# A change to a kernel

A Trainium2 kernel in Tile for eight cores. Each change is traced through the code before it is run; then its result is given, and at the end why.

## The kernel

This version passes the check below. Lines that stand in the diff are not repeated here, as marked.

~~~python
import math
import concourse.bass as bass
from concourse import mybir
from concourse.libnrt import (
    PhysicalAddress,
    get_dma_mask_from_physical,
    logical_to_physical_core_id,
)
BF = mybir.dt.bfloat16
F32 = mybir.dt.float32
ALU = mybir.AluOpType
ACT = mybir.ActivationFunctionType
AX = mybir.AxisListType
ENG = mybir.EngineType
NB = 4
C = 128
L = 1024
KC = 8
EPS = 1e-5
def input_shard_spec():
    eight = ("core_a", "core_b", "hbm")
    return {"x": (eight, None, None), "ctx_4096": (eight, None, None)}
def kernel(tc, ins, outs):
    nc = tc.nc
    out = outs[0]
    x_d, y_d = ins["x"], ins["ctx_4096"]
    i0 = lambda n: ins["L0_xattn_" + n]
    i1 = lambda n: ins["L1_xattn_" + n]
    col = lambda ap: ap[:].unsqueeze(1)
    from contextlib import ExitStack
    with ExitStack() as es:
        cst = es.enter_context(tc.tile_pool(name="cst", bufs=1))
        wts = es.enter_context(tc.tile_pool(name="wts", bufs=1))
# ... lines 34 to 42 stand in the diff
            nc.sync.dma_start(out=y[b][:], in_=y_d[b, :, :])
        w0 = {}
        for n in ("Wq", "Wk", "Wo", "Wv"):
            w0[n] = cst.tile([C, C], BF, name="l0" + n)
# ... lines 47 to 133 stand in the diff
        wT = cst.tile([128, 3, 128], BF, name="wT")
# ... lines 135 to 334 stand in the diff
            nc.vector.tensor_copy(out=ctxT[b][:], in_=pt2[:])
        SW = 512
        def o_proj(b, cc):
# ... lines 338 to 353 stand in the diff
                root = logical_to_physical_core_id(arm.logical - me, arm.node_id_4, trn_type="TRN2")
                if me == 0:
                    inc = sum(
                        bin(get_dma_mask_from_physical(
                            logical_to_physical_core_id(arm.logical + r, arm.node_id_4, trn_type="TRN2"), root)).count("1")
                        for r in range(1, 8))
                    if b == 0:
                        cc.wait_entry_barrier(synchronizes=[recv[b][:]])
                    cc.wait_inc(cc.sems[b], inc, acquire=[recv[b][:]])
                else:
                    pa = PhysicalAddress.from_phys(root, node_id=arm.node_id_4)
                    cc.remote_dma(recv[b][:, me - 1, :], ob[b][:], remote_sem=cc.sems[b],
                                  pid=pa.pnc, routing_id=pa.rid,
                                  dma_engine_mask=get_dma_mask_from_physical(arm.pa.phys, root))
            for arm in tc.SwitchCoreId([ENG.SP], n=SW):
                if arm.logical % 8 == 0:
                    nc.sync.dma_start(
                        out=out[:, :, :].rearrange("(r b) p h -> b p r h", b=NB)[b][:, 1:8, :],
                        in_=recv[b][:])
        with tc.collective(replica_groups=[list(range(8))], shared_outs=[t[:] for t in recv], sems=NB) as cc:
            q_proj(0)
            attn(0)
            q_proj(1)
            attn(1)
            o_proj(0, cc)
            attn(2)
            o_proj(1, cc)
            attn(3)
            o_proj(2, cc)
            o_proj(3, cc)
~~~

## The check

Each version is built for the chip and then run in the instruction-level simulator with its race detector on. The run must end, and the outputs must be finite and agree with the reference within bounds. A version can fail by a data race, a semaphore race, a deadlock, NaN or inf, wrong values, a read of memory that it has not written, or a refusal by the build. The simulator fills memory that was never written with NaN and refuses most reads of bytes that still belong to an earlier tile. Tile gives a tile its slot at its first write; tiles of one tag take their slots in the order in which the code first writes them, while other ready work may be reordered; a deadlock over slots is found when the kernel is built.

## Change 1, to the kernel above

~~~diff
--- before.py
+++ after.py
@@ -34,9 +34,17 @@
         big = es.enter_context(tc.tile_pool(name="big", bufs=1))
         wk2 = es.enter_context(tc.tile_pool(name="wk2", bufs=2))
         rcv = es.enter_context(tc.tile_pool(name="rcv", bufs=1))
+        drm = es.enter_context(tc.tile_pool(name="drm", bufs=1, space=bass.MemoryType.DRAM))
         psS = es.enter_context(tc.tile_pool(name="psS", bufs=2, space=bass.MemoryType.PSUM))
         psP = es.enter_context(tc.tile_pool(name="psP", bufs=2, space=bass.MemoryType.PSUM))
         psM = es.enter_context(tc.tile_pool(name="psM", bufs=2, space=bass.MemoryType.PSUM))
+        kp = lambda ap: ap[:, :].rearrange("(k p) n -> p k n", p=128)
+        SC0 = 1.0 / math.sqrt(128.0)
+        SC1 = 1.0 / math.sqrt(32.0)
+        idb = cst.tile([128, 128], BF, name="idb")
+        nc.gpsimd.memset(idb[:], 0.0)
+        nc.gpsimd.affine_select(out=idb[:], in_=idb[:], compare_op=ALU.not_equal, fill=1.0,
+                                base=0, pattern=[[-1, 128]], channel_multiplier=1)
         y = [big.tile([C, L], BF, name=f"y{b}") for b in range(NB)]
         x = [big.tile([C, L], BF, name=f"x{b}") for b in range(NB)]
         for b in range(NB):
@@ -47,87 +55,80 @@
             nc.scalar.dma_start(out=w0[n][:], in_=i0(n)[:, :])
         for b in range(NB):
             nc.scalar.dma_start(out=x[b][:], in_=x_d[b, :, :])
-        wk = wts.tile([128, KC, 256], BF, name="wk")
-        wv = wts.tile([128, KC, 256], BF, name="wv")
-        nc.sync.dma_start(out=wk[:], in_=i1("Wk")[:, :].rearrange("(k p) n -> p k n", p=128))
-        nc.sync.dma_start(out=wv[:], in_=i1("Wv")[:, :].rearrange("(k p) n -> p k n", p=128))
-        vb = cst.tile([C, 1], BF, name="vb_bv")
-        vbo = cst.tile([C, 1], BF, name="vb_bo")
-        vbq = cst.tile([1, C], BF, name="vb_bq")
-        vbk = cst.tile([1, C], BF, name="vb_bk")
-        vbq32 = cst.tile([33, C], BF, name="vb_bq32")
+        bk4 = cst.tile([4, C], BF, name="bk4")
+        bq36 = cst.tile([36, C], BF, name="bq36")
+        vb = cst.tile([C, 1], BF, name="vb")
+        vbo = cst.tile([C, 1], BF, name="vbo")
         vgw = cst.tile([C, 1], BF, name="vgw")
         vgb = cst.tile([C, 1], BF, name="vgb")
-        nc.gpsimd.dma_start(out=vbq[:], in_=i0("bq")[:].unsqueeze(0))
-        nc.gpsimd.dma_start(out=vbk[:], in_=i0("bk")[:].unsqueeze(0))
-        nc.gpsimd.dma_start(out=vbq32[32:33, :], in_=i0("bq")[:].unsqueeze(0))
-        nc.gpsimd.dma_start(out=vb[:], in_=col(i0("bv")))
-        nc.gpsimd.dma_start(out=vbo[:], in_=col(i0("bo")))
-        nc.gpsimd.dma_start(out=vgw[:], in_=col(i0("gn_w")))
-        nc.gpsimd.dma_start(out=vgb[:], in_=col(i0("gn_b")))
-        idb = cst.tile([128, 128], BF, name="idb")
-        nc.gpsimd.memset(idb[:], 0.0)
-        nc.gpsimd.affine_select(out=idb[:], in_=idb[:], compare_op=ALU.not_equal, fill=1.0,
-                                base=0, pattern=[[-1, 128]], channel_multiplier=1)
+        gwB = cst.tile([C, C], BF, name="gwB")
+        nc.gpsimd.dma_start(out=bk4[:], in_=i0("bk")[:].unsqueeze(0).to_broadcast([4, C]))
+        nc.gpsimd.dma_start(out=bq36[32:36, :], in_=i0("bq")[:].unsqueeze(0).to_broadcast([4, C]))
         msk = cst.tile([128, 8, 16], BF, name="msk")
         nc.gpsimd.memset(msk[:], 0.0)
         nc.gpsimd.affine_select(out=msk[:], in_=msk[:], compare_op=ALU.is_ge, fill=-1e30,
                                 base=0, pattern=[[-16, 8], [0, 16]], channel_multiplier=1)
         nc.gpsimd.affine_select(out=msk[:], in_=msk[:], compare_op=ALU.is_ge, fill=-1e30,
                                 base=15, pattern=[[16, 8], [0, 16]], channel_multiplier=-1)
-        sel = cst.tile([128, 8, 128], BF, name="sel")
-        nc.vector.memset(sel[:], 0.0)
-        for s in range(4):
-            nc.vector.tensor_copy(
-                out=sel[32 * s : 32 * s + 32, :, :],
-                in_=idb[32 * s : 32 * s + 32, 32 * s : 32 * s + 8].unsqueeze(2).to_broadcast([32, 8, 128]),
-            )
-        onesN = cst.tile([128, 128], F32, name="onesN")
-        nc.vector.memset(onesN[:], 1.0 / (C * L))
-        zer = cst.tile([128, 128], F32, name="zer")
-        nc.vector.memset(zer[:], 0.0)
-        nhalf = cst.tile([128, 1], F32, name="nhalf")
-        nc.vector.memset(nhalf[:], -0.5)
+        nc.gpsimd.dma_start(out=vb[:], in_=col(i0("bv")))
+        nc.gpsimd.dma_start(out=vbo[:], in_=col(i0("bo")))
+        nc.gpsimd.dma_start(out=vgw[:], in_=col(i0("gn_w")))
+        nc.gpsimd.dma_start(out=vgb[:], in_=col(i0("gn_b")))
+        nc.gpsimd.dma_start(out=gwB[:], in_=i0("gn_w")[:].unsqueeze(0).to_broadcast([C, C]))
         akv = cst.tile([128, KC, 32], BF, name="akv")
         aq = cst.tile([128, KC, 32], BF, name="aq")
-        ao = cst.tile([128, KC, 128], BF, name="ao")
+        ao = cst.tile([128, KC, 32], BF, name="ao")
         bkv = cst.tile([128, 512], BF, name="bkv")
         bq = cst.tile([128, 1024], BF, name="bq")
         bo = cst.tile([128, 1024], BF, name="bo")
-        nc.gpsimd.memset(aq[:], 0.0)
-        nc.gpsimd.memset(ao[:], 0.0)
-        nc.gpsimd.memset(bkv[:], 0.0)
-        nc.gpsimd.memset(bq[:], 0.0)
-        nc.gpsimd.memset(bo[:], 0.0)
-        kp = lambda ap: ap[:, :].rearrange("(k p) n -> p k n", p=128)
-        nc.gpsimd.dma_start(out=akv[:, :, 0:16], in_=kp(i1("Ak")))
-        nc.gpsimd.dma_start(out=akv[:, :, 16:32], in_=kp(i1("Av")))
+        yT = big.tile([128, KC, NB, 132], BF, name="yT")
+        xT = big.tile([128, KC, NB, 132], BF, name="xT", tag="xT")
+        S36 = cst.tile([128, 64], F32, name="S36")
+        l36 = cst.tile([36, 128], F32, name="l36")
+        r36 = cst.tile([36, NB, 128], F32, name="r36")
+        Lc = cst.tile([1, 36], BF, name="Lc")
+        nhalf = cst.tile([128, NB], F32, name="nhalf")
+        onesN = cst.tile([128, 128], F32, name="onesN")
+        onesB = cst.tile([128, 128], BF, name="onesB")
+        sel = cst.tile([128, 8, 128], BF, name="sel")
+        v = big.tile([128, NB, 8, 33], BF, name="v")
+        nm = [cst.tile([128, 4, 32], BF, name=f"nm{i}") for i in range(2)]
+        nc.vector.memset(yT[:, :, :, 128:129], 1.0)
+        nc.vector.memset(bkv[:], 0.0)
+        nc.vector.memset(S36[:], 0.0)
+        nc.vector.memset(l36[:], 0.0)
+        nc.vector.memset(r36[:], 0.0)
+        nc.vector.memset(Lc[:], float(L))
+        nc.vector.memset(xT[:, :, :, 128:129], 1.0)
+        nc.vector.memset(onesN[:], 1.0 / (C * L))
+        nc.vector.memset(onesB[:], 1.0)
+        nc.vector.memset(nhalf[:], -0.5)
+        nc.vector.memset(aq[:], 0.0)
+        nc.vector.memset(bq[:], 0.0)
+        nc.vector.memset(ao[:], 0.0)
+        nc.vector.memset(bo[:], 0.0)
+        nc.vector.memset(v[:, :, :, 32:33], 1.0)
+        for i in range(2):
+            nc.vector.memset(nm[i][:], 0.0)
+        nc.vector.memset(sel[:], 0.0)
+        wk = wts.tile([128, KC, 256], BF, name="wk")
+        wv = wts.tile([128, KC, 256], BF, name="wv")
+        nc.sync.dma_start(out=akv[:, :, 0:16], in_=kp(i1("Ak")))
+        nc.sync.dma_start(out=akv[:, :, 16:32], in_=kp(i1("Av")))
+        nc.sync.dma_start(out=wk[:], in_=kp(i1("Wk")))
         for s in range(4):
-            nc.gpsimd.dma_start(out=bkv[32 * s : 32 * s + 16, 0:256], in_=i1("Bk")[:, :])
-            nc.gpsimd.dma_start(out=bkv[32 * s + 16 : 32 * s + 32, 256:512], in_=i1("Bv")[:, :])
+            nc.sync.dma_start(out=bkv[32 * s : 32 * s + 16, 0:256], in_=i1("Bk")[:, :])
+            nc.sync.dma_start(out=bkv[32 * s + 16 : 32 * s + 32, 256:512], in_=i1("Bv")[:, :])
+        nc.sync.dma_start(out=wv[:], in_=kp(i1("Wv")))
+        wq = [wts.tile([128, 2, 1024], BF, name=f"wq{h}") for h in range(4)]
+        wo = [wts.tile([128, 2, 1024], BF, name=f"wo{h}") for h in range(4)]
+        ld = lambda t, n, h: nc.sync.dma_start(
+            out=t[h][:], in_=i1(n)[256 * h : 256 * h + 256, :].rearrange("(k p) n -> p k n", p=128))
+        for h in range(4):
+            ld(wq, "Wq", h)
         nc.gpsimd.dma_start(out=aq[:, :, 0:16], in_=kp(i1("Aq")))
         for s in range(4):
             nc.gpsimd.dma_start(out=bq[32 * s : 32 * s + 16, :], in_=i1("Bq")[:, :])
-        nc.gpsimd.dma_start(out=ao[:, :, 0:16], in_=kp(i1("Ao")))
-        nc.gpsimd.dma_start(out=bo[0:16, :], in_=i1("Bo")[:, :])
-        stage = lambda n: [wts.tile([128, 2, 1024], BF, name=f"{n}{h}", tag=f"stage{h}") for h in range(4)]
-        wqs = stage("wqs")
-        for h in range(4):
-            nc.sync.dma_start(out=wqs[h][:], in_=i1("Wq")[256 * h : 256 * h + 256, :].rearrange("(k p) n -> p k n", p=128))
-        wqp = wts.tile([128, KC, 2, 512], BF, name="wqp")
-        bqp = cst.tile([128, 2, 512], BF, name="bqp")
-        perm = lambda ap: ap.rearrange("p (g j d) -> p j g d", g=4, j=4, d=32)
-        unperm = lambda ap: ap.rearrange("p (j g d) -> p j g d", g=4, j=4, d=32)
-        for hh in range(2):
-            hs = slice(512 * hh, 512 * hh + 512)
-            nc.gpsimd.tensor_copy(out=unperm(bqp[:, hh, :]), in_=perm(bq[:, hs]))
-        for k in range(KC):
-            for hh in range(2):
-                hs = slice(512 * hh, 512 * hh + 512)
-                nc.gpsimd.tensor_copy(out=unperm(wqp[:, k, hh, :]), in_=perm(wqs[k // 2][:, k % 2, hs]))
-        wos = stage("wos")
-        for h in range(4):
-            nc.sync.dma_start(out=wos[h][:], in_=i1("Wo")[256 * h : 256 * h + 256, :].rearrange("(k p) n -> p k n", p=128))
         ptw = psM.tile([128, 3, 128], BF, name="ptw", tag="m")
         for i, n in enumerate(("Wq", "Wk", "Wo")):
             nc.tensor.transpose(ptw[:, i, :], w0[n][:], idb[:])
@@ -135,200 +136,246 @@
         nc.vector.tensor_copy(out=wT[:], in_=ptw[:])
         wqkf = cst.tile([128, 256], F32, name="wqkf")
         nc.scalar.copy(out=wqkf[:], in_=ptw[:, 0:2, :])
-        SC0 = 1.0 / math.sqrt(128.0)
-        R = [cst.tile([128, 128], F32, name=f"R{b}") for b in range(NB)]
-        Cc = [cst.tile([128, 128], F32, name=f"Cc{b}") for b in range(NB)]
-        bql = cst.tile([1, 128], F32, name="bql")
-        nc.vector.tensor_scalar(out=bql[:], in0=vbq[:], scalar1=float(L) * SC0, scalar2=None, op0=ALU.mult)
-        for b in range(NB):
-            nc.gpsimd.memset(R[b][:], 0.0)
-            nc.gpsimd.memset(Cc[b][:], 0.0)
-            nc.vector.tensor_copy(out=R[b][32:33, :], in_=vbq32[32:33, :])
-            nc.vector.tensor_copy(out=Cc[b][0:1, :], in_=vbk[:])
-        yT = big.tile([128, KC, NB * C], BF, name="yT")
-        x1T = big.tile([128, KC, NB * C], BF, name="x1T")
-        cv = cst.tile([128, NB], F32, name="cv")
-        st = cst.tile([128, NB, 2], F32, name="st")
-        o32 = [None] * NB
-        def l0_a(b):
-            s_col = wk2.tile([128, 1], F32, name="s_col")
-            junk = wk2.tile([128, L], BF, name="junk")
-            nc.scalar.activation(out=junk[:], in_=y[b][:], func=ACT.Copy, accum_out=s_col[:])
-            sb = wk2.tile([128, 128], F32, name="sb")
-            nc.scalar.activation(out=sb[:], in_=zer[:], func=ACT.Identity, bias=s_col[:])
+        d4 = lambda p0: idb[p0 : p0 + 4, p0 : p0 + 4].unsqueeze(2).to_broadcast([4, 4, 128])
+        nc.vector.tensor_tensor(out=r36[0:4, :, :], in0=bk4[:].unsqueeze(1).to_broadcast([4, 4, 128]),
+                                in1=d4(0), op=ALU.mult)
+        nc.vector.tensor_copy(out=l36[32:36, :], in_=bq36[32:36, :])
+        def flip(src, dst, b):
             pt = psM.tile([128, KC, 128], BF, name="pt", tag="m")
             for k in range(KC):
-                nc.tensor.transpose(pt[:, k, :], y[b][:, 128 * k : 128 * k + 128], idb[:])
-            nc.vector.tensor_copy(out=yT[:, :, 128 * b : 128 * b + 128], in_=pt[:])
-            pg = psP.tile([128, 512], F32, name="pg", tag="p")
-            for k in range(KC):
-                blk = yT[:, k, 128 * b : 128 * b + 128]
-                nc.tensor.matmul(pg[:, 0:128], lhsT=blk, rhs=blk, start=(k == 0), stop=(k == KC - 1))
-            g = wk2.tile([128, 128], BF, name="g")
-            nc.scalar.copy(out=g[:], in_=pg[:, 0:128])
-            pr = psM.tile([128, 256], F32, name="pr", tag="m")
-            nc.tensor.matmul(pr[:], lhsT=sb[:], rhs=wqkf[:], start=True, stop=True)
-            nc.vector.scalar_tensor_tensor(out=R[b][0:1, :], in0=pr[0:1, 0:128], scalar=SC0, in1=bql[:],
-                                           op0=ALU.mult, op1=ALU.add)
-            nc.scalar.mul(out=Cc[b][32:33, :], in_=pr[32:33, 128:256], mul=SC0)
-            p1 = psM.tile([128, 128], F32, name="p1", tag="m")
-            nc.tensor.matmul(p1[:], lhsT=g[:], rhs=wT[:, 1, :], start=True, stop=True)
-            t1 = wk2.tile([128, 128], BF, name="t1")
-            nc.scalar.mul(out=t1[:], in_=p1[:], mul=SC0)
-            ps = psM.tile([128, 128], F32, name="ps", tag="m")
-            nc.tensor.matmul(ps[:], lhsT=idb[:], rhs=msk[:], start=True, stop=False)
-            nc.tensor.matmul(ps[:], lhsT=R[b][:], rhs=Cc[b][:], start=False, stop=False)
-            nc.tensor.matmul(ps[:], lhsT=wT[:, 0, :], rhs=t1[:], start=False, stop=True)
-            nm0 = wk2.tile([128, 1], F32, name="nm0")
-            nc.vector.tensor_reduce(out=nm0[:], in_=ps[:], axis=AX.X, op=ALU.max, negate=True)
-            a_e = wk2.tile([128, 128], F32, name="a_e")
-            a_s = wk2.tile([128, 1], F32, name="a_s")
-            nc.scalar.activation(out=a_e[:], in_=ps[:], func=ACT.Exp, bias=nm0[:], accum_out=a_s[:])
-            a_r = wk2.tile([128, 1], F32, name="a_r")
-            nc.vector.reciprocal(out=a_r[:], in_=a_s[:])
-            a_n = wk2.tile([128, 128], BF, name="a_n")
-            nc.vector.tensor_scalar(out=a_n[:], in0=a_e[:], scalar1=a_r[:], scalar2=None, op0=ALU.mult)
-            pb = psM.tile([128, 128], F32, name="pb", tag="m")
-            nc.tensor.matmul(pb[:], lhsT=a_n[:], rhs=wT[:, 2, :], start=True, stop=True)
-            b1 = wk2.tile([128, 128], BF, name="b1")
-            nc.scalar.copy(out=b1[:], in_=pb[:])
-            pm = psM.tile([128, 132], F32, name="pm", tag="m")
-            nc.tensor.matmul(pm[:, 0:128], lhsT=w0["Wv"][:], rhs=b1[:], start=True, stop=True)
-            nc.tensor.matmul(pm[:, 128:129], lhsT=b1[:], rhs=vb[:], start=True, stop=True)
-            mt = wk2.tile([128, 128], BF, name="mt")
-            nc.scalar.copy(out=mt[:], in_=pm[:, 0:128])
-            nc.vector.tensor_tensor(out=cv[:, b : b + 1], in0=pm[:, 128:129], in1=vbo[:], op=ALU.add)
-            po = psS.tile([128, 1024], F32, name="po", tag="s")
+                nc.tensor.transpose(pt[:, k, :], src[b][:, 128 * k : 128 * k + 128], idb[:])
+            nc.vector.tensor_copy(out=dst[:, :, b, 0:128], in_=pt[:])
+        def gram(src, pg, b):
+            for k in range(KC):
+                nc.tensor.matmul(pg[:, b // 2, 132 * (b % 2) : 132 * (b % 2) + 129], lhsT=src[:, k, b, 0:128],
+                                 rhs=src[:, k, b, 0:129], start=(k == 0), stop=(k == KC - 1))
+        def parts(pg):
+            w = pg[:, :, 0:264].rearrange("p i (j n) -> p i j n", n=132)
+            return w[:, :, :, 0:128], w[:, :, :, 128:129]
+        four = lambda t: t[:].rearrange("p (i j) n -> p i j n", i=2)
+        pg = psS.tile([128, 2, 512], F32, name="pg", tag="s")
+        for b in range(NB):
+            flip(y, yT, b)
+            gram(yT, pg, b)
+        pgG, pgS = parts(pg)
+        nc.vector.tensor_copy(
+            out=S36[:].rearrange("p (r c) -> p r c", c=32)[:, :, 0:4].rearrange("p r (i j) -> p r i j", i=2),
+            in_=pgS.squeeze(3).unsqueeze(1).to_broadcast([128, 2, 2, 2]))
+        g = cst.tile([128, NB, 128], BF, name="g")
+        nc.scalar.copy(out=four(g), in_=pgG)
+        pr = psM.tile([128, 256], F32, name="pr", tag="m")
+        nc.tensor.matmul(pr[0:36, :], lhsT=S36[:, 0:36], rhs=wqkf[:], start=True, stop=False)
+        nc.tensor.matmul(pr[0:36, 128:256], lhsT=Lc[:], rhs=bk4[0:1, :], start=False, stop=True)
+        p1 = psM.tile([128, NB, 128], F32, name="p1", tag="m")
+        for b in range(NB):
+            nc.tensor.matmul(p1[:, b, :], lhsT=g[:, b, :], rhs=wT[:, 1, :], start=True, stop=True)
+        nc.vector.scalar_tensor_tensor(out=r36[32:36, :, :], in0=pr[32:36, 128:256].unsqueeze(1).to_broadcast([4, 4, 128]),
+                                       scalar=SC0, in1=d4(32), op0=ALU.mult, op1=ALU.mult)
+        nc.vector.tensor_scalar(out=l36[0:4, :], in0=pr[0:4, 0:128], scalar1=SC0, scalar2=None, op0=ALU.mult)
+        t1 = cst.tile([128, NB, 128], BF, name="t1")
+        nc.scalar.mul(out=t1[:], in_=p1[:], mul=SC0)
+        rep = lambda t: t.unsqueeze(1).to_broadcast([128, NB, 128])
+        ps = psM.tile([128, NB, 128], F32, name="ps", tag="m")
+        nc.tensor.matmul(ps[:], lhsT=idb[:], rhs=rep(msk[:].rearrange("p a b -> p (a b)")), start=True, stop=False)
+        nc.tensor.matmul(ps[:], lhsT=l36[:], rhs=r36[:], start=False, stop=False)
+        nc.tensor.matmul(ps[:], lhsT=wT[:, 0, :], rhs=t1[:], start=False, stop=True)
+        nm0 = cst.tile([128, NB], F32, name="nmx")
+        nc.vector.tensor_reduce(out=nm0[:], in_=ps[:], axis=AX.X, op=ALU.max, negate=True)
+        a_e = cst.tile([128, NB, 128], F32, name="a_e")
+        a_s = cst.tile([128, NB], F32, name="a_s")
+        for b in range(NB):
+            nc.scalar.activation(out=a_e[:, b, :], in_=ps[:, b, :], func=ACT.Exp, bias=nm0[:, b : b + 1],
+                                 accum_out=a_s[:, b : b + 1])
+        a_r = cst.tile([128, NB], F32, name="a_r")
+        nc.vector.reciprocal(out=a_r[:], in_=a_s[:])
+        a_n = cst.tile([128, NB, 128], BF, name="a_n")
+        nc.vector.tensor_tensor(out=a_n[:], in0=a_e[:], in1=a_r[:].unsqueeze(2).to_broadcast([128, NB, 128]), op=ALU.mult)
+        pb = psM.tile([128, NB, 128], F32, name="pb", tag="m")
+        for b in range(NB):
+            nc.tensor.matmul(pb[:, b, :], lhsT=a_n[:, b, :], rhs=wT[:, 2, :], start=True, stop=True)
+        b1 = cst.tile([128, NB, 128], BF, name="b1")
+        nc.scalar.copy(out=b1[:], in_=pb[:])
+        pm = psM.tile([128, NB, 128], F32, name="pm", tag="m")
+        nc.tensor.matmul(pm[:], lhsT=idb[:], rhs=rep(idb[:]), start=True, stop=False)
+        nc.tensor.matmul(pm[:], lhsT=w0["Wv"][:], rhs=b1[:], start=False, stop=True)
+        m32 = cst.tile([128, NB, 128], F32, name="m32")
+        nc.scalar.copy(out=m32[:], in_=pm[:])
+        pcv = psM.tile([128, NB], F32, name="pcv", tag="m")
+        for b in range(NB):
+            nc.tensor.matmul(pcv[:, b : b + 1], lhsT=b1[:, b, :], rhs=vb[:], start=True, stop=True)
+        cv2 = cst.tile([128, NB], F32, name="cv2")
+        nc.vector.tensor_tensor(out=cv2[:], in0=pcv[:], in1=vbo[:].to_broadcast([128, NB]), op=ALU.add)
+        pgx = psS.tile([128, 2, 512], F32, name="pgx", tag="s")
+        for b in range(NB):
+            flip(x, xT, b)
+            gram(xT, pgx, b)
+        pxG, pxS = parts(pgx)
+        gx = cst.tile([128, NB, 128], F32, name="gx")
+        nc.scalar.copy(out=four(gx), in_=pxG)
+        sx = cst.tile([128, NB], F32, name="sx")
+        nc.vector.tensor_copy(out=sx[:].rearrange("p (i j) -> p i j", i=2), in_=pxS.squeeze(3))
+        pu0 = psM.tile([128, NB], F32, name="pu0", tag="m")
+        for b in range(NB):
+            nc.tensor.matmul(pu0[:, b : b + 1], lhsT=m32[:, b, :], rhs=sx[:, b : b + 1], start=True, stop=True)
+        pz = psM.tile([128, NB, 128], F32, name="pz", tag="m")
+        for b in range(NB):
+            nc.tensor.matmul(pz[:, b, :], lhsT=gx[:, b, :], rhs=m32[:, b, :], start=True, stop=True)
+        st = cst.tile([128, 2, NB], F32, name="st")
+        sc = cst.tile([128, 2, NB], F32, name="sc")
+        wv2 = cst.tile([128, NB], F32, name="wv2")
+        zj = cst.tile([128, 128], F32, name="zj")
+        nc.vector.tensor_scalar(out=sc[:, 0, :], in0=cv2[:], scalar1=float(L), scalar2=None, op0=ALU.mult)
+        nc.vector.tensor_copy(out=st[:, 0, :], in_=pu0[:])
+        nc.vector.scalar_tensor_tensor(out=wv2[:], in0=st[:, 0, :], scalar=2.0, in1=sc[:, 0, :], op0=ALU.mult, op1=ALU.add)
+        nc.vector.tensor_tensor(out=sc[:, 1, :], in0=wv2[:], in1=cv2[:], op=ALU.mult)
+        for b in range(NB):
+            nc.vector.scalar_tensor_tensor(out=zj[:], in0=pz[:, b, :], scalar=1.0, in1=m32[:, b, :],
+                                           op0=ALU.mult, op1=ALU.mult, accum_out=st[:, 1, b : b + 1])
+        pn = psM.tile([128, 2, NB], F32, name="pn0", tag="m")
+        nc.tensor.matmul(pn[:], lhsT=onesN[:], rhs=sc[:], start=True, stop=False)
+        nc.tensor.matmul(pn[:], lhsT=onesN[:], rhs=st[:], start=False, stop=True)
+        mv = cst.tile([128, 2, NB], F32, name="mv")
+        nc.vector.tensor_copy(out=mv[:], in_=pn[:])
+        m2 = cst.tile([128, NB], F32, name="m2")
+        nc.vector.tensor_tensor(out=m2[:], in0=mv[:, 0, :], in1=mv[:, 0, :], op=ALU.mult)
+        ve = cst.tile([128, NB], F32, name="ve")
+        nc.vector.scalar_tensor_tensor(out=ve[:], in0=mv[:, 1, :], scalar=EPS, in1=m2[:], op0=ALU.add, op1=ALU.subtract)
+        rs = cst.tile([128, NB], F32, name="rs")
+        nc.gpsimd.tensor_tensor(out=rs[:], in0=ve[:], in1=nhalf[:], op=ALU.pow)
+        wp = cst.tile([128, NB, 128], BF, name="wp")
+        for b in range(NB):
+            nc.vector.scalar_tensor_tensor(out=wp[:, b, :], in0=m32[:, b, :], scalar=rs[:, b : b + 1], in1=gwB[:],
+                                           op0=ALU.mult, op1=ALU.mult)
+        dm = cst.tile([128, NB], F32, name="dm")
+        nc.vector.tensor_tensor(out=dm[:], in0=cv2[:], in1=mv[:, 0, :], op=ALU.subtract)
+        dr = cst.tile([128, NB], F32, name="dr")
+        nc.vector.tensor_tensor(out=dr[:], in0=dm[:], in1=rs[:], op=ALU.mult)
+        gbc = cst.tile([128, NB], F32, name="gbc")
+        nc.vector.tensor_tensor(out=dm[:], in0=dr[:], in1=vgw[:].to_broadcast([128, NB]), op=ALU.mult)
+        nc.vector.tensor_tensor(out=gbc[:], in0=dm[:], in1=vgb[:].to_broadcast([128, NB]), op=ALU.add)
+        dg = cst.tile([128, NB, 128], BF, name="dg")
+        for b in range(NB):
+            nc.vector.tensor_scalar(out=dg[:, b, :], in0=idb[:], scalar1=gbc[:, b : b + 1], scalar2=None, op0=ALU.mult)
+        x1T = big.tile([128, KC, NB, 128], BF, name="x1T", tag="xT")
+        for b in range(NB):
+            po = psS.tile([128, KC, 128], F32, name="po", tag="s")
             for h in range(2):
-                nc.tensor.matmul(po[:, 512 * h : 512 * h + 512], lhsT=mt[:],
-                                 rhs=x[b][:, 512 * h : 512 * h + 512], start=True, stop=True)
-            o32[b] = wk2.tile([128, L], F32, name="o32")
-            nc.vector.scalar_tensor_tensor(out=o32[b][:], in0=po[:], scalar=cv[:, b : b + 1], in1=x[b][:],
-                                           op0=ALU.add, op1=ALU.add, accum_out=st[:, b, 0:1])
-            nc.scalar.activation(out=junk[:], in_=o32[b][:], func=ACT.Square, accum_out=st[:, b, 1:2])
-            pn = psM.tile([128, 2], F32, name="pn", tag="m")
-            nc.tensor.matmul(pn[:], lhsT=onesN[:], rhs=st[:, b, :], start=True, stop=True)
-            mv = wk2.tile([128, 2], F32, name="mv")
-            nc.vector.tensor_copy(out=mv[:], in_=pn[:])
-            nv = wk2.tile([128, 1], F32, name="nv")
-            nc.vector.scalar_tensor_tensor(out=nv[:], in0=mv[:, 0:1], scalar=mv[:, 0:1], in1=mv[:, 1:2],
-                                           op0=ALU.mult, op1=ALU.subtract)
-            ve = wk2.tile([128, 1], F32, name="ve")
-            nc.vector.tensor_scalar(out=ve[:], in0=nv[:], scalar1=-1.0, scalar2=EPS, op0=ALU.mult, op1=ALU.add)
-            rs = wk2.tile([128, 1], F32, name="rs")
-            nc.gpsimd.tensor_tensor(out=rs[:], in0=ve[:], in1=nhalf[:], op=ALU.pow)
-            ga = wk2.tile([128, 1], F32, name="ga")
-            nc.vector.tensor_tensor(out=ga[:], in0=rs[:], in1=vgw[:], op=ALU.mult)
-            gb = wk2.tile([128, 1], F32, name="gb")
-            nc.vector.scalar_tensor_tensor(out=gb[:], in0=mv[:, 0:1], scalar=ga[:], in1=vgb[:],
-                                           op0=ALU.mult, op1=ALU.subtract)
-            nc.vector.tensor_scalar(out=x[b][:], in0=o32[b][:], scalar1=ga[:], scalar2=gb[:],
-                                    op0=ALU.mult, op1=ALU.subtract)
-            px = psM.tile([128, KC, 128], BF, name="px", tag="m")
-            for k in range(KC):
-                nc.tensor.transpose(px[:, k, :], x[b][:, 128 * k : 128 * k + 128], idb[:])
-            nc.vector.tensor_copy(out=x1T[:, :, 128 * b : 128 * b + 128], in_=px[:])
-        for b in range(NB):
-            l0_a(b)
-        kT = big.tile([128, 2, NB * C], BF, name="kT")
-        v = big.tile([128, NB, 8, 33], BF, name="v")
-        nc.vector.memset(v[:, :, :, 32:33], 1.0)
+                for k in range(4 * h, 4 * h + 4):
+                    nc.tensor.matmul(po[:, k, :], lhsT=x[b][:, 128 * k : 128 * k + 128], rhs=wp[:, b, :],
+                                     start=(k == 4 * h), stop=False)
+                nc.tensor.matmul(po[:, 4 * h : 4 * h + 4, :], lhsT=onesB[:], rhs=rep(dg[:, b, :]), start=False, stop=True)
+            nc.scalar.copy(out=x1T[:, 0:4, b, :], in_=po[:, 0:4, :])
+            nc.vector.tensor_copy(out=x1T[:, 4:8, b, :], in_=po[:, 4:8, :])
+        kTr = big.tile([128, 2, NB * C], BF, name="kTr")
+        kT = big.tile([128, 8, NB * C], BF, name="kT")
+        kd = drm.tile([128, 2, NB * C], BF, name="kd")
         pu = psP.tile([128, 512], F32, name="pu", tag="p")
         for k in range(KC):
             s = k % 4
-            nc.tensor.matmul(pu[32 * s : 32 * s + 32, :], lhsT=akv[:, k, :], rhs=yT[:, k, :],
+            nc.tensor.matmul(pu[32 * s : 32 * s + 32, :], lhsT=akv[:, k, :], rhs=yT[:, k, :, 0:128],
                              start=(k < 4), stop=(k >= 4))
         ukv = cst.tile([128, 512], BF, name="ukv")
         nc.scalar.mul(out=ukv[:], in_=pu[:], mul=2.0)
         for hh in range(2):
             pk = psP.tile([128, 512], F32, name="pk", tag="p")
             for k in range(KC):
-                nc.tensor.matmul(pk[:], lhsT=wk[:, k, 128 * hh : 128 * hh + 128], rhs=yT[:, k, :],
+                nc.tensor.matmul(pk[:], lhsT=wk[:, k, 128 * hh : 128 * hh + 128], rhs=yT[:, k, :, 0:128],
                                  start=(k == 0), stop=False)
             nc.tensor.matmul(pk[:], lhsT=bkv[:, 128 * hh : 128 * hh + 128], rhs=ukv[:], start=False, stop=True)
-            nc.scalar.copy(out=kT[:, hh, :], in_=pk[:])
+            nc.scalar.copy(out=kTr[:, hh, :], in_=pk[:])
+            nc.sync.dma_start(out=kd[:, hh, :], in_=kTr[:, hh, :])
+            for s in range(4):
+                nc.sync.dma_start(out=kT[32 * s : 32 * s + 32, 4 * hh : 4 * hh + 4, :],
+                                  in_=kd[:, hh, :].rearrange("(g d) t -> d g t", d=32))
+        for h in range(4):
+            ld(wo, "Wo", h)
+        nc.gpsimd.dma_start(out=ao[:, :, 0:16], in_=kp(i1("Ao")))
+        for s in range(4):
+            nc.gpsimd.dma_start(out=bo[32 * s : 32 * s + 16, :], in_=i1("Bo")[:, :])
         for b in range(NB):
             pv = psP.tile([128, 512], F32, name="pv", tag="p")
             for k in range(KC):
-                nc.tensor.matmul(pv[:, 0:256], lhsT=yT[:, k, 128 * b : 128 * b + 128], rhs=wv[:, k, :],
+                nc.tensor.matmul(pv[:, 0:256], lhsT=yT[:, k, b, 0:128], rhs=wv[:, k, :],
                                  start=(k == 0), stop=False)
             nc.tensor.matmul(pv[:, 0:256], lhsT=ukv[:, 128 * b : 128 * b + 128], rhs=bkv[:, 256:512],
                              start=False, stop=True)
             nc.vector.tensor_copy(out=v[:, b, :, 0:32], in_=pv[:, 0:256].rearrange("p (g d) -> p g d", g=8))
+        for s in range(4):
+            nc.vector.tensor_copy(
+                out=sel[32 * s : 32 * s + 32, :, :],
+                in_=idb[32 * s : 32 * s + 32, 32 * s : 32 * s + 8].unsqueeze(2).to_broadcast([32, 8, 128]),
+            )
         qT = [[wk2.tile([128, 4, 2 * C], BF, name=f"qT{hh}") for hh in range(2)] for _ in range(2)]
         def q_proj(pr_):
-            t0 = 256 * pr_
+            xs = lambda k: x1T[:, k, 2 * pr_ : 2 * pr_ + 2, :]
             pu = psP.tile([128, 512], F32, name="puq", tag="p")
             for k in range(KC):
                 s = k % 4
-                nc.tensor.matmul(pu[32 * s : 32 * s + 32, 0:256], lhsT=aq[:, k, :], rhs=x1T[:, k, t0 : t0 + 256],
+                nc.tensor.matmul(pu[32 * s : 32 * s + 32, 0:256], lhsT=aq[:, k, :], rhs=xs(k),
                                  start=(k < 4), stop=(k >= 4))
             uq = wk2.tile([128, 256], BF, name="uq")
             nc.scalar.mul(out=uq[:], in_=pu[:, 0:256], mul=2.0)
             for hh in range(2):
                 for j in range(4):
+                    ns = slice(128 * (4 * hh + j), 128 * (4 * hh + j) + 128)
                     pq = psP.tile([128, 512], F32, name="pq", tag="p")
                     for k in range(KC):
-                        nc.tensor.matmul(pq[:, 0:256], lhsT=wqp[:, k, hh, 128 * j : 128 * j + 128], rhs=x1T[:, k, t0 : t0 + 256],
+                        nc.tensor.matmul(pq[:, 0:256], lhsT=wq[k // 2][:, k % 2, ns], rhs=xs(k),
                                          start=(k == 0), stop=False)
-                    nc.tensor.matmul(pq[:, 0:256], lhsT=bqp[:, hh, 128 * j : 128 * j + 128], rhs=uq[:], start=False, stop=True)
+                    nc.tensor.matmul(pq[:, 0:256], lhsT=bq[:, ns], rhs=uq[:], start=False, stop=True)
                     nc.scalar.copy(out=qT[pr_][hh][:, j, :], in_=pq[:, 0:256])
-        SC1 = 1.0 / math.sqrt(32.0)
-        nm = [cst.tile([128, 4, 32], BF, name=f"nm{i}") for i in range(2)]
-        for i in range(2):
-            nc.vector.memset(nm[i][:], 0.0)
         recv = [rcv.tile([128, 7, 1024], BF, name=f"recv{b}") for b in range(NB)]
         ob = [big.tile([128, 1024], BF, name=f"ob{b}") for b in range(NB)]
         ctxT = {}
         def attn(b):
             pr_, bo_ = b // 2, 128 * (b % 2)
-            t0 = 128 * b
+            ts = slice(128 * b, 128 * b + 128)
             nmb = nm[b % 2]
             for hh in range(2):
                 for half in range(2):
                     pn = psS.tile([128, 2, 4, 128], F32, name="pn", tag="s")
                     for j in range(4):
                         for s in range(2):
-                            g = 2 * half + s
-                            pp = slice(32 * g, 32 * g + 32)
+                            g_ = 2 * half + s
+                            pp = slice(32 * g_, 32 * g_ + 32)
                             nc.tensor.matmul(pn[:, s, j, :], lhsT=qT[pr_][hh][pp, j, bo_ : bo_ + 128],
-                                             rhs=kT[pp, hh, t0 : t0 + 128], start=True, stop=True)
+                                             rhs=kT[pp, 4 * hh + j, ts], start=True, stop=True)
                     nc.vector.tensor_reduce(out=nmb[:, 2 * half : 2 * half + 2, 4 * hh : 4 * hh + 4], in_=pn[:],
                                             axis=AX.X, op=ALU.max, negate=True)
             pt = psM.tile([128, 128], BF, name="pnt", tag="m")
             nc.tensor.transpose(pt[:], nmb[:].rearrange("p a b -> p (a b)"), idb[:])
             nmT = wk2.tile([128, 128], BF, name="nmT")
             nc.vector.tensor_copy(out=nmT[:], in_=pt[:])
-            cx = wk2.tile([128, 32, 32], BF, name="cx")
+            cx = wk2.tile([128, 8, 4, 32], BF, name="cx")
             for hh in range(2):
                 pT = wk2.tile([128, 4, 4, 128], BF, name="pT")
                 for half in range(2):
                     pst = psS.tile([128, 2, 4, 128], F32, name="pst", tag="s")
-                    for s in range(2):
-                        g = 2 * half + s
-                        pp = slice(32 * g, 32 * g + 32)
-                        nc.tensor.matmul(pst[:, s, :, :], lhsT=kT[pp, hh, t0 : t0 + 128],
-                                         rhs=qT[pr_][hh][pp, :, bo_ : bo_ + 128], start=True, stop=False)
                     for j in range(4):
                         for s in range(2):
-                            g = 2 * half + s
-                            pp = slice(32 * g, 32 * g + 32)
+                            g_ = 2 * half + s
+                            pp = slice(32 * g_, 32 * g_ + 32)
+                            nc.tensor.matmul(pst[:, s, j, :], lhsT=kT[pp, 4 * hh + j, ts],
+                                             rhs=qT[pr_][hh][pp, j, bo_ : bo_ + 128], start=(j == 0), stop=False)
+                    for j in range(4):
+                        for s in range(2):
+                            g_ = 2 * half + s
+                            pp = slice(32 * g_, 32 * g_ + 32)
                             nc.tensor.matmul(pst[:, s, j, :], lhsT=sel[pp, 4 * hh + j, :], rhs=nmT[pp, :],
                                              start=False, stop=(j == 3))
                     nc.scalar.activation(out=pT[:, 2 * half : 2 * half + 2, :, :], in_=pst[:], func=ACT.Exp, scale=SC1)
-                    pc = psM.tile([128, 8, 33], F32, name="pc", tag="m")
+                    pc = psM.tile([128, 4, 2, 33], F32, name="pc", tag="m")
                     for s in range(2):
-                        g = 2 * half + s
                         for j in range(4):
-                            nc.tensor.matmul(pc[:, 4 * s + j, :], lhsT=pT[:, g, j, :], rhs=v[:, b, 4 * hh + g, :],
+                            nc.tensor.matmul(pc[:, j, s, :], lhsT=pT[:, 2 * half + s, j, :], rhs=v[:, b, 4 * hh + j, :],
                                              start=True, stop=True)
-                    rc = wk2.tile([128, 8, 1], F32, name="rc")
-                    nc.vector.reciprocal(out=rc[:], in_=pc[:, :, 32:33])
-                    h0 = 16 * hh + 8 * half
-                    nc.vector.tensor_tensor(out=cx[:, h0 : h0 + 8, :], in0=pc[:, :, 0:32],
-                                            in1=rc[:].to_broadcast([128, 8, 32]), op=ALU.mult)
+                    rc = wk2.tile([128, 4, 2, 1], F32, name="rc")
+                    nc.vector.reciprocal(out=rc[:], in_=pc[:, :, :, 32:33])
+                    nc.vector.tensor_tensor(out=cx[:, 4 * hh : 4 * hh + 4, 2 * half : 2 * half + 2, :],
+                                            in0=pc[:, :, :, 0:32],
+                                            in1=rc[:].to_broadcast([128, 4, 2, 32]), op=ALU.mult)
             pt2 = psM.tile([128, KC, 128], BF, name="pt2", tag="m")
-            cxf = cx[:].rearrange("p h d -> p (h d)")
+            cxf = cx[:].rearrange("p c s d -> p (c s d)")
             for k in range(KC):
                 nc.tensor.transpose(pt2[:, k, :], cxf[:, 128 * k : 128 * k + 128], idb[:])
             ctxT[b] = wk2.tile([128, KC, 128], BF, name="ctxT")
@@ -338,16 +385,19 @@
             ct = ctxT[b]
             pu = psM.tile([128, 128], F32, name="puo", tag="m")
             for k in range(KC):
-                nc.tensor.matmul(pu[:], lhsT=ao[:, k, :], rhs=ct[:, k, :], start=(k == 0), stop=(k == KC - 1))
+                s = k % 4
+                nc.tensor.matmul(pu[32 * s : 32 * s + 32, :], lhsT=ao[:, k, :], rhs=ct[:, k, :],
+                                 start=(k < 4), stop=(k >= 4))
             uo = wk2.tile([128, 128], BF, name="uo")
             nc.scalar.mul(out=uo[:], in_=pu[:], mul=2.0)
             for h in range(2):
                 hs = slice(512 * h, 512 * h + 512)
                 pf = psP.tile([128, 512], F32, name="pf", tag="p")
+                nc.tensor.matmul(pf[:], lhsT=wp[:, b, :], rhs=x[b][:, hs], start=True, stop=False)
                 for k in range(KC):
-                    nc.tensor.matmul(pf[:], lhsT=ct[:, k, :], rhs=wos[k // 2][:, k % 2, hs], start=(k == 0), stop=False)
+                    nc.tensor.matmul(pf[:], lhsT=ct[:, k, :], rhs=wo[k // 2][:, k % 2, hs], start=False, stop=False)
                 nc.tensor.matmul(pf[:], lhsT=uo[:], rhs=bo[:, hs], start=False, stop=True)
-                nc.vector.tensor_tensor(out=ob[b][:, hs], in0=pf[:], in1=x[b][:, hs], op=ALU.add)
+                nc.scalar.activation(out=ob[b][:, hs], in_=pf[:], func=ACT.Identity, bias=gbc[:, b : b + 1])
             nc.sync.dma_start(out=out[b, :, :], in_=ob[b][:])
             for arm in tc.SwitchCoreId([ENG.Pool], n=SW):
                 me = arm.logical % 8
~~~

### Trace

1. Inventory, in diff order.
 - Pools: adds DRAM pool `drm`; moves `idb` up.
 - Constants: drops `R`, `Cc`, `zer`, `bqp`, `wqp` and `stage` tags; adds `bk4`, `bq36`, `gwB`, `S36`, `l36`, `r36`, `Lc`, `onesB`. `ao` shrinks to 32 columns. Ak, Av, Bk, Bv loads move from gpsimd to sync.
 - Layer 0: batched over four batches; Gram tiles `pg`, `pgx` (tag "s"); `x1T` shares tag "xT" with `xT`.
 - K: `kTr` to DRAM `kd` to `kT` replicated on four strips.
 - q_proj, attn: natural head order, per-j matmuls, new `pc` and `cx` layouts.
 - o_proj: column-tiled LoRA, residual through `wp` and bias `gbc`.

2. SBUF space, bytes per partition.
 - wts: 4096·2 + 16384·2 = 40960.
 - big: y, x, ob, kT at 8192 each, yT and the xT slot at 8448 each, v 2112, kTr 2048: 53824.
 - rcv: 4·14336 = 57344.
 - wk2: 13344·2 = 26688.
 - cst, small tiles rounded to 32: 31456.
 The sum is 210272 against about 208 KiB. The old version by the same count is 40960 + 45120 + 57344 + 44224 + 23776 = 211424, so the new one is smaller and that one built.

3. PSUM. Tag "s" tiles are 4096 B (2 banks) times 2; "p" is one bank times 2; "m" at most 2048 B times 2. That is 4+2+2 = 8 banks. Slot order in "m": ptw, pt×4, pr, p1, ps, pb, pm, pcv, pt×4, pu0, pz, pn0. Does any producer need a third live slot? `ps` needs a slot of "m" to come free; pr is consumed by the `r36` and `l36` writes, which need only pr and constants. `pn0` needs a slot of "m" to come free; pu0's is freed by `st[:, 0, :]`'s copy. No cycle. In "s", `pgx` follows `pg`, and `po` waits for pg's two readers.

4. Gram banks. Batches 0 and 1 share bank 0 at columns 0–128 and 132–260. Batch 1's first matmul clears the bank's bits (the Trainium skill's PSUM page). Does that hurt batch 0? Its eight matmuls all depend on one copy into `yT` and come earlier in the code; its sum is complete and only data is read after. Column 128 of each row comes from `memset(yT[:, :, :, 128:129], 1.0)`, so it gives the channel sums.

5. Rank-36 bias. `S36` columns 0–3 and 32–35 receive the four sums; other columns are zero. `pr[0:36]` gets s·Wq and s·Wk, then `Lc`·bk adds 1024·bk to the second half. Rows 0–3: l36 = SC0·(Wq s), r36 = bk times a 4×4 identity. Rows 32–35: l36 = bq, r36 = SC0·(Wk s + L bk) times identity. Rows 4–31 are zeroed by memsets. Only batch-matching terms survive in `ps`, which equals the old R/Cc product. Reads of `pr[32:36]` lie in written rows; `d4(32)` starts at the same partition as the output. One PSUM input each.

6. Norm statistics. `pm` = I + Wv^T b1, so o = m32^T x + cv2. Sum over L is pu0 + L·cv2: `st[:,0]` + `sc[:,0]`. The square sum is trace(M^T G M) + (2u + L cv)·cv: `st[:,1]` from `pz`·`m32`, `sc[:,1]` from wv2·cv2. Both go through `onesN`. `ve` = E[o²] + EPS − mean², right sign. `accum_out` previously summed an add/add form; with mult/mult a sum is also needed. The Trainium skill does not say which reduction this form takes; no printed line contradicts a sum.

7. `wp` = M·rs·gw along the free axis (`gwB` has gw in every row), and `gbc` = (cv − mean)·rs·gw + gb. `po[:, k, :]` = x-block^T·wp, plus ones^T·diag(gbc). Starts occur at k = 0 in bank 0 and k = 4 in bank 1; k = 1–3 find clear bits and overwrite, then the `onesB` matmul adds over the bank. ScalarE reads bank 0 and VectorE bank 1, so those two readers do not share a bank. `x1T` takes the xT slot: xT's last readers are the x Grams, upstream of `wp`.

8. K replication. `kd[:, hh, :].rearrange("(g d) t -> d g t", d=32)` is [32, 4, 512], and the target `kT[32s:32s+32, 4hh:4hh+4, :]` matches. DMA queue order gives no completion order, as the Trainium skill's DMA page states. The store and reload name the same tile `kd`, so Tile's RAW tracking places the wait. All eight group slots and four strips are written before attn.

9. Heads. Query chunk c = 4hh+j, strip g_ gives head 4c+g_, whose KV group is c: `kT[pp, 4*hh+j, ts]`, `v[:, b, 4*hh+j, :]`. First trip hh=0, half=0, j=0, s=0: head 0, group 0. Middle hh=1, half=0, j=0, s=1: head 17, group 4. Last: head 31, group 7. `cx` index (c, strip) flattens to head order, matching Wo's natural rows. `nmT` row 32·g_ + c meets `sel[pp, c, :]`, still correct.

10. Row tiles. In `pn` and `pst`, bank s receives only row strip 2·half+s, so two row tiles never share a bank. In `pst`, start at j = 0 clears the bank, j = 1–3 overwrite, and the sel matmuls add. The four regions are all written before those.

11. o_proj. k = 0–3 start four separate quadrants, k = 4–7 accumulate. `ao` columns 16–31 are zero, `bo` strips 32s..32s+15 carry Bo and the rest zero, so the sum over strips restores the full LoRA term. `pf` begins with `wp`^T·x, and x[b] is no longer overwritten, so the residual x1 is complete once `bias=gbc` is added.

12. Moved loads. Sync DMAs cannot cast. Could Ak or Bk be another dtype? Wk and y already go through sync into bf16 tiles; the input dtypes of the LoRA arrays are not printed, but an odd one out has no support. The bkv memset precedes its DMAs through Tile's WAW tracking. The partial tiles `aq`, `ao`, `bq`, `bo` and `nm` have memsets.

13. Forecast. No fault was followed to a failure. Riskiest new access is the DRAM round trip of `kd`, closed by both DMAs naming the same tracked tile. Remaining risks are build details of new forms and rounding of `wp` to bf16, comparable with the old bf16 x1. A pass is expected.

Verdict before the run: it passes the check (chance of passing: 80 in 100).

### Result

The version passed the check.

## Why change 1 passed

A near version deadlocked:

~~~text
concourse.bass_interp.DeadlockException: Deadlock detected!
Tile nm0_341 (needed by I-342, InstTensorReduce from kernel.py::183) is waiting for a slot of tag 'nm0' (without tag= or offset=, a tile's tag is its name) of pool 'cst' (bufs=1); all of that tag's slots are held by nm0_188.
If the tiles on a line above must be live at the same time, raise bufs= for their tag or give some of them another tag.
Core 0, ins I-345, InstActivation from kernel.py::187 deadlocked waiting for instruction I-342, InstTensorReduce from kernel.py::183 to complete in instruction I-345
[cut]
~~~

From that version to this one:

~~~diff
--- before.py
+++ after.py
@@ -180,5 +180,5 @@
         nc.tensor.matmul(ps[:], lhsT=l36[:], rhs=r36[:], start=False, stop=False)
         nc.tensor.matmul(ps[:], lhsT=wT[:, 0, :], rhs=t1[:], start=False, stop=True)
-        nm0 = cst.tile([128, NB], F32, name="nm0")
+        nm0 = cst.tile([128, NB], F32, name="nmx")
         nc.vector.tensor_reduce(out=nm0[:], in_=ps[:], axis=AX.X, op=ALU.max, negate=True)
         a_e = cst.tile([128, NB, 128], F32, name="a_e")
@@ -263,5 +263,5 @@
                 for k in range(4 * h, 4 * h + 4):
                     nc.tensor.matmul(po[:, k, :], lhsT=x[b][:, 128 * k : 128 * k + 128], rhs=wp[:, b, :],
-                                     start=True, stop=False)
+                                     start=(k == 4 * h), stop=False)
                 nc.tensor.matmul(po[:, 4 * h : 4 * h + 4, :], lhsT=onesB[:], rhs=rep(dg[:, b, :]), start=False, stop=True)
             nc.scalar.copy(out=x1T[:, 0:4, b, :], in_=po[:, 0:4, :])
@@ -357,5 +357,5 @@
                             pp = slice(32 * g_, 32 * g_ + 32)
                             nc.tensor.matmul(pst[:, s, j, :], lhsT=kT[pp, 4 * hh + j, ts],
-                                             rhs=qT[pr_][hh][pp, j, bo_ : bo_ + 128], start=True, stop=False)
+                                             rhs=qT[pr_][hh][pp, j, bo_ : bo_ + 128], start=(j == 0), stop=False)
                     for j in range(4):
                         for s in range(2):
@@ -363,5 +363,5 @@
                             pp = slice(32 * g_, 32 * g_ + 32)
                             nc.tensor.matmul(pst[:, s, j, :], lhsT=sel[pp, 4 * hh + j, :], rhs=nmT[pp, :],
-                                             start=False, stop=True)
+                                             start=False, stop=(j == 3))
                     nc.scalar.activation(out=pT[:, 2 * half : 2 * half + 2, :, :], in_=pst[:], func=ACT.Exp, scale=SC1)
                     pc = psM.tile([128, 4, 2, 33], F32, name="pc", tag="m")
~~~

The place that could most easily have broken is a name in pool `cst`. In Tile a tile without `tag=` takes its name as its tag, and tiles of one tag share `bufs` slots. `cst` has `bufs=1`.

The list `nm = [cst.tile([128, 4, 32], BF, name=f"nm{i}") for i in range(2)]` already makes a tag `nm0`. Its first tile is written early by `nc.vector.memset(nm[i][:], 0.0)` and is still used in `attn(2)`.

The line that keeps the version from this deadlock is `nm0 = cst.tile([128, NB], F32, name="nmx")`, which gives the softmax maximum its own slot.

The other hunks change only the `start` and `stop` flags of the matmuls into `po` and `pst`. They neither make nor remove a wait for a slot, but they matter for the values. With `start=True` on every block, each start clears the written-bits of its whole bank, so the later `start=False` matmuls would overwrite all blocks of the bank but the last instead of adding to them. The near version did not get far enough to show this.

The near version named it `name="nm0"`. Its message says `nm0_341`, needed by the `InstTensorReduce`, waits for tag `nm0` of pool `cst`, held by `nm0_188`. The holder is `nm[0]`, the only other tile of that tag in `cst`. It cannot be released, because `attn` needs queries from `x1T`, which needs `wp`, `rs`, `m32` and the softmax that this reduce feeds. The cycle is certain on every schedule, and the waiting `InstActivation` of line 187 is, counted from the hunk that starts at line 180, the `ACT.Exp` reading `bias=nm0[:, b : b + 1]`.

In the kernel before the change the softmax tile was `wk2.tile([128, 1], F32, name="nm0")`. The different pool, `wk2`, kept the two apart.

The trace in hindsight. The forecast was right. It rested on finding no fault, and the risk behind the near version's deadlock went untested: step 3 examined slots of PSUM tags only, and no step compared names within `cst`, where the softmax tile had just moved beside `nm{i}`. The byte sums of step 2, 210272 and 211424, recount exactly.

Step 6 rested on a guess that `accum_out` sums for mult/mult, and step 12 on unprinted dtypes of the LoRA arrays. The pass supports both for the simulator and build; a chip run is not run.

To carry over. When a change moves tiles into a single-buffer pool, compare every tile name there, including names built by f-strings, since equal names share a slot. If the earlier holder's last use depends on the later tile, the build deadlocks.
